# Self-attention over image positions added to a 1x1 convolution

A Trainium2 kernel in raw Bass, and a series of changes to it. Each change is traced through the code, then its result is given.

For each image the kernel first projects eight 512-column chunks of `x` into keys, queries, values (with `wv` and `wf1T` folded together) and a convolution, then attends over eight blocks of 512 queries, each block taking 16 pairs of key tiles. The tensor engine multiplies high and low float32r halves into PSUM tensors `ps_s`, `ps_m` and `ps_o`; the scalar engine makes most high halves and the exponentials, and the vector engine makes the low halves, the maxima, the reciprocals and most scaling. The gpsimd engine sums `probs` into `acc` and adds the scaled result `o_raw` to `conv` (the vector engine does so for the very last block), which the sync queue stores. The negated maximum enters the scores through two extra rows of `queries` against rows of ones in `keys`. Hand-overs between engines are ordered by counting semaphores, whose awaited values in the main loops are computed from the image, block, chunk and pair numbers.

## The inputs

The reference program's inputs, by name, type and shape:

~~~text
x: float32 [4, 256, 64, 64]
L0_conv_Wq: float32 [32, 256]
L0_conv_bq: float32 [32]
L0_conv_Wk: float32 [32, 256]
L0_conv_bk: float32 [32]
L0_conv_Wv: float32 [256, 256]
L0_conv_bv: float32 [256]
L0_conv_gamma: float32 []
L0_conv_Wf: float32 [256, 512]
L0_conv_bf: float32 [256]
~~~

## The kernel

This version passes the check below.

~~~python
import concourse.bass as bass
from concourse import mybir
from contextlib import ExitStack
F32 = mybir.dt.float32
F32R = mybir.dt.float32r
ALU = mybir.AluOpType
ACT = mybir.ActivationFunctionType
AX_X = mybir.AxisListType.X
P = 128
W = 512
def attention_conv(nc, x, wkqT, wv, wf1T, wf2T, vectors, out):
    IMAGES, C_IN, N = x.shape
    CK = wkqT.shape[1] // 2
    VECTORS = vectors.shape[1]
    KT = C_IN // P
    CHUNKS = N // W
    JT = N // P
    PAIRS = JT // 2
    QT = W // P
    JC = W // P
    MAXMM = QT * CHUNKS
    R3 = 3 * CK
    RM = R3 + 2
    SCALE = float(CK) ** -0.5
    LAST = CHUNKS - 1
    PB = 4
    FIN_SLOT = 11
    IP = 4
    assert C_IN == KT * P == 2 * P and R3 == 96 and CHUNKS == 8 and PAIRS == 16
    x_v = x.rearrange("b (k p) n -> b p k n", p=P)
    out_v = out.rearrange("b (k p) n -> b p k n", p=P)
    with ExitStack() as ctx:
        def sb(name, shape, dt):
            return ctx.enter_context(nc.sbuf_tensor(name, shape, dt))
        def sem(name):
            return ctx.enter_context(nc.semaphore(name))
        keys = sb("keys", [RM, N], F32R)
        queries = sb("queries", [RM, N], F32R)
        q_stat = sb("q_stat", [R3, W], F32R)
        val_hi = sb("val_hi", [P, JT, C_IN], F32R)
        val_lo = sb("val_lo", [P, JT, C_IN], F32R)
        conv = sb("conv", [P, KT, N], F32)
        xf = sb("xf", [P, 2, KT, W], F32)
        probs = sb("probs", [P, PB, 2, W], F32)
        hi = sb("hi", [P, 2, 2, W], F32R)
        lo = sb("lo", [P, 2, 2, W], F32R)
        acc = sb("acc", [P, 2, W], F32)
        acc_sum = sb("acc_sum", [P, W], F32)
        acc_hi = sb("acc_hi", [P, W], F32R)
        acc_lo = sb("acc_lo", [P, W], F32R)
        o_raw = sb("o_raw", [P, KT, W], F32)
        part_max = sb("part_max", [P, QT, CHUNKS], F32)
        cols = sb("cols", [P, QT, RM], F32R)
        inv_sum = sb("inv_sum", [P, W], F32)
        neg_max = sb("neg_max", [P, QT, 1], F32)
        wvf_hi = sb("wvf_hi", [P, KT, C_IN], F32R)
        wvf_lo = sb("wvf_lo", [P, KT, C_IN], F32R)
        wf2_hi = sb("wf2_hi", [P, KT, C_IN], F32R)
        wf2_lo = sb("wf2_lo", [P, KT, C_IN], F32R)
        wkq_hi = sb("wkq_hi", [P, KT, 4, CK], F32R)
        wkq_lo = sb("wkq_lo", [P, KT, 4, CK], F32R)
        kq = sb("kq", [P, W], F32R)
        place_k = sb("place_k", [P, R3], F32R)
        place_q = sb("place_q", [P, R3], F32R)
        ident = sb("ident", [P, P], F32R)
        ones = sb("ones", [P, P], F32R)
        vec = sb("vec", [P, VECTORS], F32)
        bv_c, bf_c, gam = vec[:, 0:KT], vec[:, KT:2 * KT], vec[:, 2 * KT:2 * KT + 1]
        bkq = vec[:, 2 * KT + 1:2 * KT + 2]
        bias = sb("bias", [P, KT], F32)
        raw = conv[:, 0, :]
        wv_raw = raw[:, 0:512].rearrange("p (k n) -> p k n", k=KT)
        wf1_raw = raw[:, 512:1024].rearrange("p (k n) -> p k n", k=KT)
        wf2_raw = raw[:, 1024:1536].rearrange("p (k n) -> p k n", k=KT)
        wkq_raw = raw[:, 1536:1536 + KT * 2 * CK].rearrange("p (k n) -> p k n", k=KT)
        id_raw = raw[:, 1792:1920]
        ps_s = ctx.enter_context(nc.psum_tensor("ps_s", [P, 4, W], F32))
        ps_m = ctx.enter_context(nc.psum_tensor("ps_m", [P, 2, W], F32))
        ps_o = ctx.enter_context(nc.psum_tensor("ps_o", [P, KT, W], F32))
        wkq_loaded, wvf_loaded, wf2_loaded = sem("wkq_loaded"), sem("wvf_loaded"), sem("wf2_loaded")
        vec_loaded = sem("vec_loaded")
        id_zeroed = sem("id_zeroed")
        id_made = sem("id_made")
        wkq_hi_done, wf2_hi_done = sem("wkq_hi_done"), sem("wf2_hi_done")
        wkq_split, wf2_split = sem("wkq_split"), sem("wf2_split")
        w_split = sem("w_split")
        wvf_ready = sem("wvf_ready")
        wvf_hi_done = sem("wvf_hi_done")
        consts_done = sem("consts_done")
        x_loaded = [sem(f"x_loaded{i}") for i in range(2)]
        x_hi_done = sem("x_hi_done")
        x_split = sem("x_split")
        kq_ready, kq_hi_done, kq_split = sem("kq_ready"), sem("kq_hi_done"), sem("kq_split")
        k_placed, q_placed, k_out, q_out = sem("k_placed"), sem("q_placed"), sem("k_out"), sem("q_out")
        conv_ready, conv_done = sem("conv_ready"), sem("conv_done")
        v_ready, v_hi_done, v_free = sem("v_ready"), sem("v_hi_done"), sem("v_free")
        q_stat_ready = sem("q_stat_ready")
        m_ready, m_free = sem("m_ready"), sem("m_free")
        neg_max_done, cols_hi_done, cols_ready = sem("neg_max_done"), sem("cols_hi_done"), sem("cols_ready")
        rows_ready, max_rows_copied = sem("rows_ready"), sem("max_rows_copied")
        s_ready, probs_done, exp_done = sem("s_ready"), sem("probs_done"), sem("exp_done")
        p_hi_done, p_lo_done, pv_done = sem("p_hi_done"), sem("p_lo_done"), sem("pv_done")
        acc_done, acc_folded = sem("acc_done"), sem("acc_folded")
        acc_hi_done, acc_lo_done = sem("acc_hi_done"), sem("acc_lo_done")
        sums0_ready = sem("sums0_ready")
        sums_ready, inv_done, last_sums_copied = sem("sums_ready"), sem("inv_done"), sem("last_sums_copied")
        o_copied0, o_copied1, o_raw_free = sem("o_copied0"), sem("o_copied1"), sem("o_raw_free")
        o_scaled, finished = sem("o_scaled"), sem("finished")
        stored = [sem(f"stored{i}") for i in range(CHUNKS)]
        def span(n):
            return bass.ds(n * W, W)
        def snap(eng, value):
            return value if isinstance(value, int) else eng.snap(value)
        def images(eng, project, attend, finish_last):
            def project_image(b, first):
                project(b, 0, 0, None if first else 0, False)
                project(b, 0, 1, None if first else 1, False)
                with eng.Fori(1, CHUNKS // 2 - 1) as c2:
                    project(b, c2, 0, None, False)
                    project(b, c2, 1, None, False)
                project(b, CHUNKS // 2 - 1, 0, None, False)
                project(b, CHUNKS // 2 - 1, 1, None, True)
            def attend_image(b, last_image):
                attend(b, 0, True, False, last_image)
                with eng.Fori(1, LAST) as n:
                    attend(b, n, False, False, last_image)
                attend(b, LAST, False, True, last_image)
            project_image(0, True)
            with eng.Fori(0, IMAGES - 1) as b:
                attend_image(b, False)
                project_image(b + 1, False)
            attend_image(IMAGES - 1, True)
            finish_last(IMAGES * CHUNKS)
        block = ctx.enter_context(nc.Block())
        @block.sync
        def _(sp):
            def load(b, c):
                sp.dma_start(xf[:, c % 2], x_v[bass.ds(b, 1), :, :, c * W:(c + 1) * W].rearrange(
                    "b p k n -> p (b k) n")).then_inc(x_loaded[c % 2], 16)
            def store(b, n):
                sp.wait_ge(finished, b * CHUNKS + (n + 2))
                sp.dma_start(out_v[bass.ds(b, 1), :, :, n * W:(n + 1) * W].rearrange("b p k n -> p (b k) n"),
                             conv[:, :, n * W:(n + 1) * W]).then_inc(stored[n], 16)
            for c in range(CHUNKS):
                if c >= 2:
                    sp.wait_ge(x_split, c - 1)
                load(0, c)
                if c == 0:
                    sp.dma_start(vec[:], vectors).then_inc(vec_loaded, 16)
                    sp.dma_start(wf2_raw, wf2T.rearrange("(k p) n -> p k n", p=P)).then_inc(wf2_loaded, 16)
                    sp.dma_start(wv_raw, wv.rearrange("(k p) n -> p k n", p=P)).then_inc(wvf_loaded, 16)
                    sp.dma_start(wf1_raw, wf1T.rearrange("(k p) n -> p k n", p=P)).then_inc(wvf_loaded, 16)
            with sp.Fori(0, IMAGES - 1) as b:
                stores = {0: (0, 1), 2: range(2, LAST), LAST: (LAST,)}
                for c in range(CHUNKS):
                    for n in stores.get(c, ()):
                        store(b, n)
                    sp.wait_ge(x_split, b * CHUNKS + (CHUNKS + c - 1))
                    sp.wait_ge(stored[c], b * 16 + 16)
                    load(b + 1, c)
            for n in range(CHUNKS):
                store(IMAGES - 1, n)
            for n in range(CHUNKS):
                sp.wait_ge(stored[n], 16 * IMAGES)
        @block.tensor
        def _(pe):
            def fold_weights():
                pe.wait_ge(wvf_loaded, 32)
                pe.wait_ge(vec_loaded, 16)
                for ct in range(KT):
                    for k in range(KT):
                        nc.tensor.matmul(ps_o[:, ct, 0:C_IN], wv_raw[:, k, ct * P:(ct + 1) * P], wf1_raw[:, k, :],
                                         start=(k == 0), stop=(k == KT - 1))
                for ot in range(KT):
                    for k in range(KT):
                        last = nc.tensor.matmul(ps_m[:, ot, 0:1], wf1_raw[:, k, ot * P:(ot + 1) * P], bv_c[:, k:k + 1],
                                                start=(k == 0), stop=(k == KT - 1))
                last.then_inc(wvf_ready, 1)
            def product3(dst, a_hi, a_lo, b_hi, b_lo, halfway=None):
                terms = [(a, b, k) for k in range(KT) for a, b in ((a_hi, b_hi), (a_hi, b_lo), (a_lo, b_hi))]
                for i, (a, b, k) in enumerate(terms):
                    if i == len(terms) // 2 and halfway:
                        halfway()
                    last = nc.tensor.matmul(dst, a(k), b(k), start=(i == 0), stop=(i == len(terms) - 1))
                return last
            def max_scores(B, k):
                i, c = k % QT, k // QT
                pe.wait_ge(m_free, B * MAXMM + k + 1)
                nc.tensor.matmul(ps_m[:, k % 2], q_stat[:, i * P:(i + 1) * P], keys[0:R3, c * W:(c + 1) * W],
                                 start=True, stop=True).then_inc(m_ready, 1)
            def project(b, c2, p, finishing, last_chunk):
                c = c2 * 2 + p
                C = snap(pe, b * CHUNKS + c)
                xh = lambda k: hi[:, p, k, :]
                xl = lambda k: lo[:, p, k, :]
                def project_kq():
                    product3(ps_s[:, 0], lambda k: wkq_hi[:, k], lambda k: wkq_lo[:, k], xh, xl).then_inc(kq_ready, 1)
                def place_kq():
                    pe.wait_ge(kq_split, C + 1)
                    nc.tensor.matmul(ps_s[0:R3, 0], place_k[:], kq[:], start=True, stop=True).then_inc(k_placed, 1)
                    nc.tensor.matmul(ps_s[0:R3, 1], place_q[:], kq[:], start=True, stop=True).then_inc(q_placed, 1)
                def convolve(ot, halfway=None):
                    product3(ps_s[:, 2 + ot], lambda k: wf2_hi[:, k, ot * P:(ot + 1) * P],
                             lambda k: wf2_lo[:, k, ot * P:(ot + 1) * P], xh, xl, halfway).then_inc(conv_ready, 1)
                def project_values(j):
                    if j % 2 == 0:
                        pe.wait_ge(v_free, C * 2 + (j // 2 + 1))
                    last = product3(ps_o[:, j // 2, (j % 2) * C_IN:(j % 2 + 1) * C_IN],
                                    lambda k: hi[:, p, k, j * P:(j + 1) * P], lambda k: lo[:, p, k, j * P:(j + 1) * P],
                                    lambda k: wvf_hi[:, k], lambda k: wvf_lo[:, k])
                    if j % 2:
                        last.then_inc(v_ready, 1)
                def max_scores_0(j):
                    if j == 0:
                        pe.wait_ge(k_out, C + 1)
                        pe.wait_ge(q_stat_ready, b * (CHUNKS + 1) + 1)
                    pe.wait_ge(m_free, b * (CHUNKS * MAXMM) + (c * QT + (j + 1)))
                    nc.tensor.matmul(ps_m[:, j % 2], q_stat[:, j * P:(j + 1) * P], keys[0:R3, span(c)],
                                     start=True, stop=True).then_inc(m_ready, 1)
                pe.wait_ge(x_split, C + 1)
                if last_chunk:
                    project_kq()
                    convolve(0)
                    convolve(1, place_kq)
                    max_scores_0(0)
                    max_scores_0(1)
                    project_values(0)
                    max_scores_0(2)
                    max_scores_0(3)
                    project_values(1)
                    project_values(2)
                    turn_columns(b * CHUNKS)
                    project_values(3)
                    pe.wait_ge(q_out, C + 1)
                    pe.wait_ge(max_rows_copied, b * CHUNKS + 1)
                    scores(0, 0)
                    pe.wait_ge(conv_done, C * 2 + 2)
                    scores(0, 1)
                    return
                very_first = isinstance(C, int) and C == 0
                if very_first:
                    pe.wait_ge(wkq_split, 1)
                project_kq()
                if very_first:
                    fold_weights()
                    pe.wait_ge(wf2_split, 1)
                convolve(0)
                if finishing == 0:
                    sum_probs(b * CHUNKS)
                convolve(1, place_kq)
                if very_first:
                    pe.wait_ge(w_split, 1)
                    pe.wait_ge(consts_done, 1)
                if finishing == 0:
                    pe.wait_ge(o_copied0, b * CHUNKS)
                    pe.wait_ge(o_copied1, b * CHUNKS)
                for j in range(JC):
                    project_values(j)
                    if j == JC - 1:
                        pe.wait_ge(q_out, C + 1)
                        pe.wait_ge(conv_done, C * 2 + 2)
                    if j == 1 and finishing == 0:
                        pe.wait_ge(last_sums_copied, b)
                    max_scores_0(j)
            def turn_columns(B):
                pe.wait_ge(cols_ready, B + 1)
                for i in range(QT):
                    last = nc.tensor.matmul(ps_m[0:RM, 0, i * P:(i + 1) * P], cols[:, i, :], ident[:],
                                            start=True, stop=True)
                last.then_inc(rows_ready, 1)
            def sum_probs(B):
                pe.wait_ge(acc_lo_done, B)
                nc.tensor.matmul(ps_m[:, 1], ones[:], acc_hi[:], start=True, stop=False)
                nc.tensor.matmul(ps_m[:, 1], ones[:], acc_lo[:], start=False, stop=True).then_inc(sums_ready, 1)
            def scores(n, t):
                for h in range(2):
                    j = 2 * t + h
                    last = nc.tensor.matmul(ps_s[:, 2 * (t % 2) + h], keys[:, j * P:(j + 1) * P], queries[:, span(n)],
                                            start=True, stop=True)
                last.then_inc(s_ready, 1)
            def attend(b, n, first, last_block, last_image):
                B = snap(pe, b * CHUNKS + n)
                for t in range(PAIRS):
                    if not first and t == FIN_SLOT:
                        if not last_block:
                            pe.wait_ge(m_free, B * MAXMM + (2 * MAXMM + 2))
                        sum_probs(B)
                    if t == FIN_SLOT + 1 and not last_block:
                        turn_columns(B + 1)
                    if not first and t == FIN_SLOT + 4:
                        pe.wait_ge(inv_done, B * IP)
                    lead = {c: [(v, hi, h, c) for h in range(2) for v in (val_hi, val_lo)] for c in range(KT)}
                    trail = {c: [(val_hi, lo, h, c) for h in range(2)] for c in range(KT)}
                    if t < PAIRS - 1:
                        terms = lead[0] + lead[1] + trail[0] + trail[1]
                    else:
                        terms = lead[0] + trail[0] + lead[1] + trail[1]
                    after_lead = max(i for i, term in enumerate(terms) if term[1] is hi) + 1
                    if t == 0 and not last_block:
                        pe.wait_ge(q_stat_ready, b * (CHUNKS + 1) + (n + 2))
                        max_scores(B + 1, 0)
                        max_scores(B + 1, 1)
                    pe.wait_ge(p_hi_done, B * PAIRS + (t + 1))
                    if t == 0 and first:
                        pe.wait_ge(v_free, b * (2 * CHUNKS) + (2 * CHUNKS + 2))
                    elif t == 0:
                        pe.wait_ge(o_copied0, B)
                    for i, (v, p, h, c) in enumerate(terms):
                        if p is lo and terms[i - 1][1] is hi:
                            pe.wait_ge(p_lo_done, B * PAIRS + (t + 1))
                        if i == after_lead:
                            if t < PAIRS - 2:
                                scores(n, t + 2)
                            elif not last_block:
                                if t == PAIRS - 2:
                                    pe.wait_ge(max_rows_copied, B + 2)
                                scores(n + 1, t + 2 - PAIRS)
                        if t == 0 and i == len(lead[0]) and not first:
                            pe.wait_ge(o_copied1, B)
                        last = nc.tensor.matmul(ps_o[:, c], v[:, 2 * t + h, c * P:(c + 1) * P], p[:, t % 2, h, :],
                                                start=(t == 0 and i in (0, len(lead[0]))),
                                                stop=(t == PAIRS - 1 and i in (5, 11)))
                        if t == PAIRS - 1 and i == 5:
                            last.then_inc(sums0_ready, 1)
                        if i == len(terms) - 1:
                            last.then_inc(pv_done, 1)
                        k = 3 * t + i // 4
                        if not last_block and i % 4 == 1 and k < MAXMM and k > 1:
                            max_scores(B + 1, k)
            def finish_last(B):
                sum_probs(B)
            images(pe, project, attend, finish_last)
        @block.scalar
        def _(act):
            act.dma_start(wkq_raw, wkqT.rearrange("(k p) n -> p k n", p=P)).then_inc(wkq_loaded, 16)
            act.wait_ge(id_made, 1)
            nc.scalar.activation(inv_sum[:, 0:1], id_raw[:, 0:1], ACT.Exp)
            act.wait_ge(wkq_loaded, 16)
            nc.scalar.activation(wkq_hi[:].rearrange("p k (r u) c -> p k r (u c)", r=2),
                                 wkq_raw.unsqueeze(2).broadcast_to((P, KT, 2, 2 * CK)), ACT.Copy).then_inc(wkq_hi_done, 1)
            def split_x(C, p, k, reused):
                act.wait_ge(x_loaded[p], k * 16)
                if reused:
                    act.wait_ge(v_ready, C * 2 - 2)
                nc.scalar.activation(hi[:, p], xf[:, p], ACT.Copy).then_inc(x_hi_done, 1)
            def project(b, c2, p, finishing, last_chunk):
                c = c2 * 2 + p
                C = snap(act, b * CHUNKS + c)
                if isinstance(C, int) and C == 0:
                    split_x(0, 0, 1, False)
                    act.wait_ge(wf2_loaded, 16)
                    nc.scalar.activation(wf2_hi[:], wf2_raw, ACT.Copy).then_inc(wf2_hi_done, 1)
                if finishing == 0:
                    split_acc(b * CHUNKS)
                act.wait_ge(kq_ready, C + 1)
                if isinstance(C, int) and C == 0:
                    act.wait_ge(vec_loaded, 16)
                nc.scalar.activation(kq[:], ps_s[:, 0], ACT.Identity, bias=bkq).then_inc(kq_hi_done, 1)
                if isinstance(C, int) and C == 0:
                    act.wait_ge(wvf_ready, 1)
                    nc.scalar.activation(wvf_hi[:], ps_o[:, :, 0:C_IN], ACT.Copy).then_inc(wvf_hi_done, 1)
                    act.wait_ge(w_split, 1)
                def keys_out():
                    act.wait_ge(k_placed, C + 1)
                    nc.scalar.activation(keys[0:R3, span(c)], ps_s[0:R3, 0], ACT.Copy).then_inc(k_out, 1)
                def queries_out():
                    act.wait_ge(q_placed, C + 1)
                    nc.scalar.activation(queries[0:R3, span(c)], ps_s[0:R3, 1], ACT.Copy).then_inc(q_out, 1)
                def conv_out(ot):
                    act.wait_ge(conv_ready, C * 2 + (ot + 1))
                    nc.scalar.activation(conv[:, ot, span(c)], ps_s[:, 2 + ot], ACT.Identity,
                                         bias=bias[:, ot:ot + 1]).then_inc(conv_done, 1)
                if finishing == 0:
                    act.wait_ge(sums_ready, b * CHUNKS)
                    nc.scalar.activation(inv_sum[:], ps_m[:, 1], ACT.Copy).then_inc(last_sums_copied, 1)
                if last_chunk:
                    conv_out(0)
                    keys_out()
                    queries_out()
                    conv_out(1)
                else:
                    if finishing == 0:
                        act.wait_ge(pv_done, b * (CHUNKS * PAIRS))
                    split_x(C + 1, 1 - p, b * (CHUNKS // 2) + (c2 + p) + 1, not (isinstance(c, int) and c == 0))
                    conv_out(0)
                    keys_out()
                    queries_out()
                    conv_out(1)
                for h in range(2):
                    act.wait_ge(v_ready, C * 2 + (h + 1))
                    nc.scalar.activation(val_hi[:, bass.ds(c * JC + 2 * h, 2), :],
                                         ps_o[:, h].rearrange("p (j c) -> p j c", j=2), ACT.Copy).then_inc(v_hi_done, 1)
                if last_chunk:
                    B = b * CHUNKS
                    act.wait_ge(s_ready, B * PAIRS + 1)
                    nc.scalar.activation(hi[:, 0], ps_s[:, 0:2], ACT.Exp, scale=SCALE).then_inc(p_hi_done, 1)
                    nc.scalar.activation(probs[:, 0], ps_s[:, 0:2], ACT.Exp, scale=SCALE).then_inc(probs_done, 1)
                    act.sem_inc(exp_done, 1)
                    exp(b * CHUNKS, 1, None)
            def exp(B, t, pool_count):
                banks = ps_s[:, 2 * (t % 2):2 * (t % 2) + 2]
                act.wait_ge(s_ready, B * PAIRS + (t + 1))
                nc.scalar.activation(hi[:, t % 2], banks, ACT.Exp, scale=SCALE).then_inc(p_hi_done, 1)
                if pool_count is not None:
                    act.wait_ge(acc_done, pool_count)
                nc.scalar.activation(probs[:, t % PB], banks, ACT.Exp, scale=SCALE).then_inc(probs_done, 1)
                nc.scalar.activation(banks, banks, ACT.Exp, scale=SCALE).then_inc(exp_done, 1)
            def added(B, t):
                return B * (PAIRS - 1) + max(t, 1)
            def copy_sums(B):
                act.wait_ge(sums0_ready, B)
                act.wait_ge(finished, B)
                nc.scalar.activation(o_raw[:, 0], ps_o[:, 0], ACT.Identity, scale=gam).then_inc(o_copied0, 1)
            def split_acc(B):
                act.wait_ge(acc_folded, B)
                nc.scalar.activation(acc_hi[:], acc_sum[:], ACT.Copy).then_inc(acc_hi_done, 1)
            def attend(b, n, first, last_block, last_image):
                B = snap(act, b * CHUNKS + n)
                for t in range(PAIRS):
                    if t == 2 and not first:
                        split_acc(B)
                    if t == PAIRS - 1:
                        if last_block and not last_image:
                            act.wait_ge(pv_done, B * PAIRS + (PAIRS - 1))
                            split_x(B + 1, 0, b * (CHUNKS // 2) + (CHUNKS // 2 + 1), False)
                        copy_sums(B + 1)
                    ahead = t + 2
                    if ahead < PB:
                        exp(B, ahead, None if first else B * (PAIRS - 1) + (ahead + 1 - PB))
                    elif ahead < PAIRS:
                        exp(B, ahead, added(B, ahead - PB))
                    elif not last_block:
                        exp(B + 1, ahead - PAIRS, added(B, ahead - PB))
            images(act, project, attend, split_acc)
        @block.vector
        def _(dve):
            nc.vector.memset(ones[:].bitcast(F32), 1.0)
            nc.vector.memset(cols[:].bitcast(F32), 0.0)
            dve.wait_ge(wkq_hi_done, 1)
            nc.vector.tensor_tensor(wkq_lo[:].rearrange("p k (r u) c -> p k r (u c)", r=2),
                                    wkq_raw.unsqueeze(2).broadcast_to((P, KT, 2, 2 * CK)),
                                    wkq_hi[:].bitcast(F32).rearrange("p k (r u) c -> p k r (u c)", r=2),
                                    ALU.subtract).then_inc(wkq_split, 1)
            def setup_constants():
                dve.wait_ge(id_made, 1)
                nc.vector.tensor_copy(ident[:], id_raw)
                for g, (from_k, from_q) in enumerate([(0, 1), (0, 3), (2, 1)]):
                    s = slice(g * CK, (g + 1) * CK)
                    nc.vector.tensor_copy(place_k[:, s], id_raw[:, from_k * CK:(from_k + 1) * CK])
                    nc.vector.tensor_copy(place_q[:, s], id_raw[:, from_q * CK:(from_q + 1) * CK])
            def setup_wf2():
                dve.wait_ge(wf2_hi_done, 1)
                nc.vector.tensor_tensor(wf2_lo[:], wf2_raw, wf2_hi[:].bitcast(F32), ALU.subtract).then_inc(wf2_split, 1)
            def setup_values():
                dve.wait_ge(wvf_hi_done, 1)
                nc.vector.tensor_tensor(wvf_lo[:], ps_o[:, :, 0:C_IN], wvf_hi[:].bitcast(F32), ALU.subtract)
                nc.vector.scalar_tensor_tensor(bias[:], ps_m[:, :, 0], gam, bf_c, ALU.mult, ALU.add).then_inc(w_split, 1)
            dve.sem_inc(v_free, 2)
            dve.sem_inc(m_free, 2)
            def split_x(C, p):
                dve.wait_ge(x_hi_done, C + 1)
                nc.vector.tensor_tensor(lo[:, p], xf[:, p], hi[:, p].bitcast(F32), ALU.subtract).then_inc(x_split, 1)
            def chunk_max(B, i, c):
                dve.wait_ge(m_ready, B * MAXMM + (c * QT + (i + 1)))
                nc.vector.reduce_max(part_max[:, i, bass.ds(c, 1)], ps_m[:, i % 2], AX_X).then_inc(m_free, 1)
            def project(b, c2, p, finishing, last_chunk):
                c = c2 * 2 + p
                C = snap(dve, b * CHUNKS + c)
                def kq_lo():
                    dve.wait_ge(kq_hi_done, C + 1)
                    tail = kq[2 * CK:4 * CK]
                    nc.vector.scalar_tensor_tensor(tail, ps_s[2 * CK:4 * CK, 0], bkq[2 * CK:4 * CK], tail.bitcast(F32),
                                                   ALU.add, ALU.subtract).then_inc(kq_split, 1)
                def values_lo(h):
                    dve.wait_ge(v_hi_done, C * 2 + (h + 1))
                    split_v(c, h)
                if last_chunk:
                    kq_lo()
                    chunk_max(b * CHUNKS, 0, c)
                    chunk_max(b * CHUNKS, 1, c)
                    chunk_max(b * CHUNKS, 2, c)
                    chunk_max(b * CHUNKS, 3, c)
                    max_columns(b * CHUNKS)
                    values_lo(0)
                    copy_max_rows(b * CHUNKS, 0)
                    set_q_stat(1)
                    values_lo(1)
                    dve.wait_ge(probs_done, b * CHUNKS * PAIRS + 1)
                    nc.vector.tensor_tensor(lo[:, 0], probs[:, 0], hi[:, 0].bitcast(F32), ALU.subtract).then_inc(p_lo_done, 1)
                    return
                if isinstance(C, int) and C == 0:
                    split_x(0, 0)
                    setup_wf2()
                    setup_constants()
                if finishing == 0:
                    copy_sums(b * CHUNKS)
                    split_acc(b * CHUNKS)
                kq_lo()
                if isinstance(C, int) and C == 0:
                    setup_values()
                if isinstance(c, int) and c == 0:
                    dve.wait_ge(q_out, C + 1)
                    set_q_stat(0)
                split_x(C + 1, 1 - p)
                chunk_max(b * CHUNKS, 0, c)
                chunk_max(b * CHUNKS, 1, c)
                if finishing is not None:
                    invert_copied_sums(b, 2 * finishing)
                values_lo(0)
                chunk_max(b * CHUNKS, 2, c)
                if finishing is not None:
                    invert_copied_sums(b, 2 * finishing + 1)
                chunk_max(b * CHUNKS, 3, c)
                values_lo(1)
            def split_v(c, h):
                j2 = bass.ds(c * JC + 2 * h, 2)
                nc.vector.tensor_tensor(val_lo[:, j2, :], ps_o[:, h].rearrange("p (j c) -> p j c", j=2),
                                        val_hi[:, j2, :].bitcast(F32), ALU.subtract).then_inc(v_free, 1)
            def split_p(B, t):
                dve.wait_ge(exp_done, B * PAIRS + (t + 1))
                nc.vector.tensor_tensor(lo[:, t % 2], ps_s[:, 2 * (t % 2):2 * (t % 2) + 2],
                                        hi[:, t % 2].bitcast(F32), ALU.subtract).then_inc(p_lo_done, 1)
            def split_acc(B):
                dve.wait_ge(acc_hi_done, B)
                nc.vector.tensor_tensor(acc_lo[:], acc_sum[:], acc_hi[:].bitcast(F32), ALU.subtract).then_inc(acc_lo_done, 1)
            def set_q_stat(n):
                nc.vector.tensor_copy(q_stat[:], queries[0:R3, span(n)].bitcast(F32)).then_inc(q_stat_ready, 1)
            def max_columns(B):
                dve.wait_ge(m_free, B * MAXMM + (MAXMM + 2))
                nc.vector.tensor_reduce(neg_max[:], part_max[:], AX_X, ALU.max, negate=True).then_inc(neg_max_done, 1)
                dve.wait_ge(neg_max_done, B + 1)
                nc.vector.tensor_copy(cols[:, :, R3:R3 + 1], neg_max[:]).then_inc(cols_hi_done, 1)
                dve.wait_ge(cols_hi_done, B + 1)
                nc.vector.tensor_tensor(cols[:, :, R3 + 1:R3 + 2], neg_max[:], cols[:, :, R3:R3 + 1].bitcast(F32),
                                        ALU.subtract).then_inc(cols_ready, 1)
            def invert_copied_sums(b, i):
                dve.wait_ge(last_sums_copied, b)
                s = slice(i * (W // IP), (i + 1) * (W // IP))
                nc.vector.reciprocal(inv_sum[:, s], inv_sum[:, s]).then_inc(inv_done, 1)
            def invert_sums(B, parts):
                dve.wait_ge(sums_ready, B)
                for i in parts:
                    s = slice(i * (W // IP), (i + 1) * (W // IP))
                    nc.vector.reciprocal(inv_sum[:, s], ps_m[:, 1, s]).then_inc(inv_done, 1)
            def copy_max_rows(B, n):
                dve.wait_ge(rows_ready, B + 1)
                nc.vector.tensor_copy(queries[R3:RM, span(n)], ps_m[R3:RM, 0]).then_inc(max_rows_copied, 1)
            def scale_sums(B):
                dve.wait_ge(o_copied0, B)
                dve.wait_ge(o_copied1, B)
                dve.wait_ge(inv_done, B * IP)
                nc.vector.tensor_tensor(o_raw[:], o_raw[:], inv_sum[:].unsqueeze(1).broadcast_to((P, KT, W)),
                                        ALU.mult).then_inc(o_scaled, 1)
            def copy_sums(B):
                dve.wait_ge(pv_done, B * PAIRS)
                dve.wait_ge(finished, B)
                nc.vector.tensor_scalar(o_raw[:, 1], ps_o[:, 1], gam, None, ALU.mult).then_inc(o_copied1, 1)
            def attend(b, n, first, last_block, last_image):
                B = snap(dve, b * CHUNKS + n)
                for t in range(PAIRS):
                    if t == 0 and not first:
                        copy_sums(B)
                    if t == FIN_SLOT and not last_block:
                        max_columns(B + 1)
                    if t == FIN_SLOT and not first:
                        invert_sums(B, range(0, 2))
                    if t == FIN_SLOT + 1 and not last_block:
                        copy_max_rows(B + 1, n + 1)
                    if t == FIN_SLOT + 1 and not first:
                        invert_sums(B, range(2, 3))
                    if t == FIN_SLOT + 2 and not first:
                        invert_sums(B, range(3, 4))
                        scale_sums(B)
                    if t == PAIRS - 1 and not last_block:
                        set_q_stat((n + 2) % CHUNKS)
                    ks = [k for k in (3 * t, 3 * t + 1, 3 * t + 2) if k < MAXMM and not last_block]
                    for k in ks[:2]:
                        chunk_max(B + 1, k % QT, k // QT)
                    if t < PAIRS - 1 or not last_block:
                        if t > 0 or not first:
                            dve.wait_ge(pv_done, B * PAIRS + t)
                        split_p(B, t + 1)
                    for k in ks[2:]:
                        chunk_max(B + 1, k % QT, k // QT)
                    if t == 2 and not first:
                        split_acc(B)
                    if t == PAIRS - 1 and last_block and not last_image:
                        split_x(B + 1, 0)
            def finish_last(B):
                copy_sums(B)
                split_acc(B)
                invert_sums(B, range(IP))
                scale_sums(B)
                dve.wait_ge(o_scaled, B)
                dve.wait_ge(finished, B)
                nc.vector.tensor_tensor(conv[:, :, span(LAST)], conv[:, :, span(LAST)], o_raw[:],
                                        ALU.add).then_inc(finished, 1)
            images(dve, project, attend, finish_last)
        @block.gpsimd
        def _(pool):
            nc.gpsimd.memset(id_raw, 0.0).then_inc(id_zeroed, 1)
            pool.wait_ge(id_zeroed, 1)
            nc.gpsimd.affine_select(out=id_raw, in_=id_raw, compare_op=ALU.not_equal, fill=1.0, base=0,
                                    pattern=[[-1, P]], channel_multiplier=1).then_inc(id_made, 1)
            pool.wait_ge(id_made, 1)
            nc.gpsimd.memset(keys[R3:RM, :].bitcast(F32), 1.0).then_inc(consts_done, 1)
            pool.sem_inc(finished, 1)
            def add(B, t):
                pool.wait_ge(probs_done, B * PAIRS + (t + 1))
                if t == 1:
                    nc.gpsimd.tensor_tensor(acc[:], probs[:, 0], probs[:, 1], ALU.add).then_inc(acc_done, 1)
                else:
                    pool.wait_ge(acc_done, B * (PAIRS - 1) + (t - 1))
                    nc.gpsimd.tensor_tensor(acc[:], acc[:], probs[:, t % PB], ALU.add).then_inc(acc_done, 1)
            def finish(B, n):
                pool.wait_ge(o_scaled, B)
                nc.gpsimd.tensor_tensor(conv[:, :, span(n)], conv[:, :, span(n)], o_raw[:], ALU.add).then_inc(finished, 1)
            def project(b, c2, p, finishing, last_chunk):
                if finishing == 0:
                    B = b * CHUNKS
                    pool.wait_ge(o_copied0, B)
                    pool.wait_ge(o_copied1, B)
                    pool.wait_ge(inv_done, B * IP)
                    nc.gpsimd.tensor_tensor(o_raw[:], o_raw[:], inv_sum[:].unsqueeze(1).broadcast_to((P, KT, W)),
                                            ALU.mult).then_inc(o_scaled, 1)
                    finish(B, LAST)
            def attend(b, n, first, last_block, last_image):
                B = snap(pool, b * CHUNKS + n)
                if first:
                    add(B, 1)
                for t in range(PAIRS):
                    if t == FIN_SLOT + 2 and not first:
                        finish(B, n - 1)
                    if t == PAIRS - 2:
                        pool.wait_ge(acc_done, B * (PAIRS - 1) + (PAIRS - 1))
                        nc.gpsimd.tensor_tensor(acc_sum[:], acc[:, 0], acc[:, 1], ALU.add).then_inc(acc_folded, 1)
                    if t < PAIRS - 2:
                        add(B, t + 2)
                    elif not last_block and t == PAIRS - 1:
                        pool.wait_ge(acc_folded, B + 1)
                        add(B + 1, 1)
            images(pool, project, attend, lambda B: None)
def kernel(**inputs):
    import numpy as np
    import concourse.bacc as bacc
    from concourse.bass_utils import run_bass_kernel_spmd
    x = np.asarray(inputs["x"])
    images, c, h, w = x.shape
    arg = {name.removeprefix("L0_conv_"): np.asarray(a) for name, a in inputs.items()}
    vectors = np.zeros((P, 2 * (c // P) + 2), np.float32)
    vectors[:, 0:c // P] = arg["bv"].reshape(-1, P).T
    vectors[:, c // P:2 * (c // P)] = arg["bf"].reshape(-1, P).T
    vectors[:, -2] = arg["gamma"]
    vectors[:, -1] = np.concatenate([arg["bk"], arg["bq"], arg["bk"], arg["bq"]])
    arrays = {
        "x": x.reshape(images, c, h * w),
        "wkqT": np.concatenate([arg["Wk"], arg["Wq"]]).T,
        "wv": arg["Wv"],
        "wf1T": arg["Wf"][:, :c].T, "wf2T": arg["Wf"][:, c:].T,
        "vectors": vectors,
    }
    arrays = {name: np.ascontiguousarray(a) for name, a in arrays.items()}
    nc = bacc.Bacc("TRN2", target_bir_lowering=False, num_devices=1)
    args = [nc.dram_tensor(name, a.shape, mybir.dt.from_np(a.dtype), kind="ExternalInput").ap()
            for name, a in arrays.items()]
    out = nc.dram_tensor("out", (images, c, h * w), F32, kind="ExternalOutput").ap()
    attention_conv(nc, *args, out)
    result = run_bass_kernel_spmd(nc, [arrays], core_ids=[0])
    return result.results[0]["out"].reshape(images, c, h, w)
~~~

## The check

Each version is built for the chip and then run in the instruction-level simulator with its race detector on. The run must end, and the outputs must be finite and agree with the reference within bounds. A version can fail by a data race (a PSUM bank conflict among them), a semaphore race, a deadlock, NaN or inf, wrong values, a read of memory that it has not written, or a refusal by the build. The simulator fills memory that was never written with NaN and refuses most reads of bytes that still belong to an earlier tile.

## Change 1, to the kernel above

~~~diff
--- before.py
+++ after.py
@@ -147,9 +147,6 @@
                 load(0, c)
                 if c == 0:
                     sp.dma_start(vec[:], vectors).then_inc(vec_loaded, 16)
-                    sp.dma_start(wf2_raw, wf2T.rearrange("(k p) n -> p k n", p=P)).then_inc(wf2_loaded, 16)
-                    sp.dma_start(wv_raw, wv.rearrange("(k p) n -> p k n", p=P)).then_inc(wvf_loaded, 16)
-                    sp.dma_start(wf1_raw, wf1T.rearrange("(k p) n -> p k n", p=P)).then_inc(wvf_loaded, 16)
             with sp.Fori(0, IMAGES - 1) as b:
                 stores = {0: (0, 1), 2: range(2, LAST), LAST: (LAST,)}
                 for c in range(CHUNKS):
@@ -250,7 +247,6 @@
                 convolve(1, place_kq)
                 if very_first:
                     pe.wait_ge(w_split, 1)
-                    pe.wait_ge(consts_done, 1)
                 if finishing == 0:
                     pe.wait_ge(o_copied0, b * CHUNKS)
                     pe.wait_ge(o_copied1, b * CHUNKS)
@@ -333,6 +329,9 @@
         @block.scalar
         def _(act):
             act.dma_start(wkq_raw, wkqT.rearrange("(k p) n -> p k n", p=P)).then_inc(wkq_loaded, 16)
+            act.dma_start(wv_raw, wv.rearrange("(k p) n -> p k n", p=P)).then_inc(wvf_loaded, 16)
+            act.dma_start(wf1_raw, wf1T.rearrange("(k p) n -> p k n", p=P)).then_inc(wvf_loaded, 16)
+            act.dma_start(wf2_raw, wf2T.rearrange("(k p) n -> p k n", p=P)).then_inc(wf2_loaded, 16)
             act.wait_ge(id_made, 1)
             nc.scalar.activation(inv_sum[:, 0:1], id_raw[:, 0:1], ACT.Exp)
             act.wait_ge(wkq_loaded, 16)
@@ -363,9 +362,6 @@
                 def keys_out():
                     act.wait_ge(k_placed, C + 1)
                     nc.scalar.activation(keys[0:R3, span(c)], ps_s[0:R3, 0], ACT.Copy).then_inc(k_out, 1)
-                def queries_out():
-                    act.wait_ge(q_placed, C + 1)
-                    nc.scalar.activation(queries[0:R3, span(c)], ps_s[0:R3, 1], ACT.Copy).then_inc(q_out, 1)
                 def conv_out(ot):
                     act.wait_ge(conv_ready, C * 2 + (ot + 1))
                     nc.scalar.activation(conv[:, ot, span(c)], ps_s[:, 2 + ot], ACT.Identity,
@@ -376,7 +372,6 @@
                 if last_chunk:
                     conv_out(0)
                     keys_out()
-                    queries_out()
                     conv_out(1)
                 else:
                     if finishing == 0:
@@ -384,7 +379,6 @@
                     split_x(C + 1, 1 - p, b * (CHUNKS // 2) + (c2 + p) + 1, not (isinstance(c, int) and c == 0))
                     conv_out(0)
                     keys_out()
-                    queries_out()
                     conv_out(1)
                 for h in range(2):
                     act.wait_ge(v_ready, C * 2 + (h + 1))
@@ -434,8 +428,6 @@
             images(act, project, attend, split_acc)
         @block.vector
         def _(dve):
-            nc.vector.memset(ones[:].bitcast(F32), 1.0)
-            nc.vector.memset(cols[:].bitcast(F32), 0.0)
             dve.wait_ge(wkq_hi_done, 1)
             nc.vector.tensor_tensor(wkq_lo[:].rearrange("p k (r u) c -> p k r (u c)", r=2),
                                     wkq_raw.unsqueeze(2).broadcast_to((P, KT, 2, 2 * CK)),
@@ -448,6 +440,9 @@
                     s = slice(g * CK, (g + 1) * CK)
                     nc.vector.tensor_copy(place_k[:, s], id_raw[:, from_k * CK:(from_k + 1) * CK])
                     nc.vector.tensor_copy(place_q[:, s], id_raw[:, from_q * CK:(from_q + 1) * CK])
+                nc.vector.memset(ones[:].bitcast(F32), 1.0)
+                nc.vector.memset(cols[:].bitcast(F32), 0.0)
+                nc.vector.memset(keys[R3:RM, :].bitcast(F32), 1.0)
             def setup_wf2():
                 dve.wait_ge(wf2_hi_done, 1)
                 nc.vector.tensor_tensor(wf2_lo[:], wf2_raw, wf2_hi[:].bitcast(F32), ALU.subtract).then_inc(wf2_split, 1)
@@ -471,11 +466,15 @@
                     tail = kq[2 * CK:4 * CK]
                     nc.vector.scalar_tensor_tensor(tail, ps_s[2 * CK:4 * CK, 0], bkq[2 * CK:4 * CK], tail.bitcast(F32),
                                                    ALU.add, ALU.subtract).then_inc(kq_split, 1)
+                def queries_out():
+                    dve.wait_ge(q_placed, C + 1)
+                    nc.vector.tensor_copy(queries[0:R3, span(c)], ps_s[0:R3, 1]).then_inc(q_out, 1)
                 def values_lo(h):
                     dve.wait_ge(v_hi_done, C * 2 + (h + 1))
                     split_v(c, h)
                 if last_chunk:
                     kq_lo()
+                    queries_out()
                     chunk_max(b * CHUNKS, 0, c)
                     chunk_max(b * CHUNKS, 1, c)
                     chunk_max(b * CHUNKS, 2, c)
@@ -498,6 +497,7 @@
                 kq_lo()
                 if isinstance(C, int) and C == 0:
                     setup_values()
+                queries_out()
                 if isinstance(c, int) and c == 0:
                     dve.wait_ge(q_out, C + 1)
                     set_q_stat(0)
@@ -602,8 +602,6 @@
             pool.wait_ge(id_zeroed, 1)
             nc.gpsimd.affine_select(out=id_raw, in_=id_raw, compare_op=ALU.not_equal, fill=1.0, base=0,
                                     pattern=[[-1, P]], channel_multiplier=1).then_inc(id_made, 1)
-            pool.wait_ge(id_made, 1)
-            nc.gpsimd.memset(keys[R3:RM, :].bitcast(F32), 1.0).then_inc(consts_done, 1)
             pool.sem_inc(finished, 1)
             def add(B, t):
                 pool.wait_ge(probs_done, B * PAIRS + (t + 1))
~~~

The change issues the three weight loads from the scalar queue, moves `queries_out` to the vector engine, and moves the constant memsets into `setup_constants`, dropping `consts_done`. Two things are to be checked: whether `w_split` orders the memsets of `ones`, `cols` and `keys[R3:RM]` before the tensor engine reads them, and whether `queries_out` can raise `q_out` for every chunk without a circular wait.

In chunk 0 the vector engine issues `setup_constants()` with the three memsets, then `kq_lo()`, then `setup_values()`, whose last instruction carries `.then_inc(w_split, 1)`. The op that carries `w_split` comes later in the vector engine's queue than the memsets, its increment fires at its completion, and the kernel before the change already had `ones` and `cols` behind a later `w_split` for the tensor engine. The tensor engine passes `pe.wait_ge(w_split, 1)` before `project_values(0)`. Its reads of `ones` in `sum_probs`, `cols` in `turn_columns` and all 98 rows of `keys` in `scores` come later, while `max_scores_0` reads `keys[0:R3]` only. `w_split` covers all three.

`queries_out` waits for `q_placed` at `C + 1`, which `place_kq` raises after `kq_split` at `C + 1`. In both branches `kq_lo()` precedes `queries_out()`. In chunk 0 `setup_values()` lies between and needs `wvf_hi_done`, fed by `fold_weights()`, which the tensor engine issues before `place_kq`. Each chunk thus raises `q_out` once, with no circle.

The moved loads give `wvf_loaded` 2 x 16 = 32 and `wf2_loaded` 16, the counts awaited.

Verdict: it passes the check.

Result: the version passed the check.

## Change 2, on top of change 1

~~~diff
--- before.py
+++ after.py
@@ -332,8 +332,6 @@
             act.dma_start(wv_raw, wv.rearrange("(k p) n -> p k n", p=P)).then_inc(wvf_loaded, 16)
             act.dma_start(wf1_raw, wf1T.rearrange("(k p) n -> p k n", p=P)).then_inc(wvf_loaded, 16)
             act.dma_start(wf2_raw, wf2T.rearrange("(k p) n -> p k n", p=P)).then_inc(wf2_loaded, 16)
-            act.wait_ge(id_made, 1)
-            nc.scalar.activation(inv_sum[:, 0:1], id_raw[:, 0:1], ACT.Exp)
             act.wait_ge(wkq_loaded, 16)
             nc.scalar.activation(wkq_hi[:].rearrange("p k (r u) c -> p k r (u c)", r=2),
                                  wkq_raw.unsqueeze(2).broadcast_to((P, KT, 2, 2 * CK)), ACT.Copy).then_inc(wkq_hi_done, 1)
@@ -385,11 +383,7 @@
                     nc.scalar.activation(val_hi[:, bass.ds(c * JC + 2 * h, 2), :],
                                          ps_o[:, h].rearrange("p (j c) -> p j c", j=2), ACT.Copy).then_inc(v_hi_done, 1)
                 if last_chunk:
-                    B = b * CHUNKS
-                    act.wait_ge(s_ready, B * PAIRS + 1)
-                    nc.scalar.activation(hi[:, 0], ps_s[:, 0:2], ACT.Exp, scale=SCALE).then_inc(p_hi_done, 1)
-                    nc.scalar.activation(probs[:, 0], ps_s[:, 0:2], ACT.Exp, scale=SCALE).then_inc(probs_done, 1)
-                    act.sem_inc(exp_done, 1)
+                    exp(b * CHUNKS, 0, None)
                     exp(b * CHUNKS, 1, None)
             def exp(B, t, pool_count):
                 banks = ps_s[:, 2 * (t % 2):2 * (t % 2) + 2]
@@ -404,7 +398,7 @@
             def copy_sums(B):
                 act.wait_ge(sums0_ready, B)
                 act.wait_ge(finished, B)
-                nc.scalar.activation(o_raw[:, 0], ps_o[:, 0], ACT.Identity, scale=gam).then_inc(o_copied0, 1)
+                nc.scalar.activation(o_raw[:, 0], ps_o[:, 0], ACT.Copy).then_inc(o_copied0, 1)
             def split_acc(B):
                 act.wait_ge(acc_folded, B)
                 nc.scalar.activation(acc_hi[:], acc_sum[:], ACT.Copy).then_inc(acc_hi_done, 1)
@@ -480,12 +474,11 @@
                     chunk_max(b * CHUNKS, 2, c)
                     chunk_max(b * CHUNKS, 3, c)
                     max_columns(b * CHUNKS)
-                    values_lo(0)
                     copy_max_rows(b * CHUNKS, 0)
                     set_q_stat(1)
+                    values_lo(0)
                     values_lo(1)
-                    dve.wait_ge(probs_done, b * CHUNKS * PAIRS + 1)
-                    nc.vector.tensor_tensor(lo[:, 0], probs[:, 0], hi[:, 0].bitcast(F32), ALU.subtract).then_inc(p_lo_done, 1)
+                    split_p(b * CHUNKS, 0)
                     return
                 if isinstance(C, int) and C == 0:
                     split_x(0, 0)
@@ -512,6 +505,8 @@
                     invert_copied_sums(b, 2 * finishing + 1)
                 chunk_max(b * CHUNKS, 3, c)
                 values_lo(1)
+                if finishing == 1:
+                    scale_sums(b * CHUNKS)
             def split_v(c, h):
                 j2 = bass.ds(c * JC + 2 * h, 2)
                 nc.vector.tensor_tensor(val_lo[:, j2, :], ps_o[:, h].rearrange("p (j c) -> p j c", j=2),
@@ -549,12 +544,13 @@
                 dve.wait_ge(o_copied0, B)
                 dve.wait_ge(o_copied1, B)
                 dve.wait_ge(inv_done, B * IP)
-                nc.vector.tensor_tensor(o_raw[:], o_raw[:], inv_sum[:].unsqueeze(1).broadcast_to((P, KT, W)),
-                                        ALU.mult).then_inc(o_scaled, 1)
+                nc.vector.scalar_tensor_tensor(o_raw[:], o_raw[:], gam[:, 0:1],
+                                               inv_sum[:].unsqueeze(1).broadcast_to((P, KT, W)),
+                                               ALU.mult, ALU.mult).then_inc(o_scaled, 1)
             def copy_sums(B):
                 dve.wait_ge(pv_done, B * PAIRS)
                 dve.wait_ge(finished, B)
-                nc.vector.tensor_scalar(o_raw[:, 1], ps_o[:, 1], gam, None, ALU.mult).then_inc(o_copied1, 1)
+                nc.vector.tensor_copy(o_raw[:, 1], ps_o[:, 1]).then_inc(o_copied1, 1)
             def attend(b, n, first, last_block, last_image):
                 B = snap(dve, b * CHUNKS + n)
                 for t in range(PAIRS):
@@ -591,10 +587,6 @@
                 split_acc(B)
                 invert_sums(B, range(IP))
                 scale_sums(B)
-                dve.wait_ge(o_scaled, B)
-                dve.wait_ge(finished, B)
-                nc.vector.tensor_tensor(conv[:, :, span(LAST)], conv[:, :, span(LAST)], o_raw[:],
-                                        ALU.add).then_inc(finished, 1)
             images(dve, project, attend, finish_last)
         @block.gpsimd
         def _(pool):
@@ -615,13 +607,7 @@
                 nc.gpsimd.tensor_tensor(conv[:, :, span(n)], conv[:, :, span(n)], o_raw[:], ALU.add).then_inc(finished, 1)
             def project(b, c2, p, finishing, last_chunk):
                 if finishing == 0:
-                    B = b * CHUNKS
-                    pool.wait_ge(o_copied0, B)
-                    pool.wait_ge(o_copied1, B)
-                    pool.wait_ge(inv_done, B * IP)
-                    nc.gpsimd.tensor_tensor(o_raw[:], o_raw[:], inv_sum[:].unsqueeze(1).broadcast_to((P, KT, W)),
-                                            ALU.mult).then_inc(o_scaled, 1)
-                    finish(B, LAST)
+                    finish(b * CHUNKS, LAST)
             def attend(b, n, first, last_block, last_image):
                 B = snap(pool, b * CHUNKS + n)
                 if first:
@@ -637,7 +623,7 @@
                     elif not last_block and t == PAIRS - 1:
                         pool.wait_ge(acc_folded, B + 1)
                         add(B + 1, 1)
-            images(pool, project, attend, lambda B: None)
+            images(pool, project, attend, lambda B: finish(B, LAST))
 def kernel(**inputs):
     import numpy as np
     import concourse.bacc as bacc
~~~

The change moves the `gam` factor into `scale_sums`, leaves `LAST`'s scaling to vector and its addition to gpsimd, uses `exp` and `split_p` for the first pair, and puts `copy_max_rows` before `values_lo(0)`. Two things are to be checked: whether `rows_ready` can be reached without the `v_free` increment of `values_lo(0)`, and whether every block's `o_raw` is scaled by `gam` once before `finish`.

`copy_max_rows(b * CHUNKS, 0)` waits for `rows_ready`, raised by `turn_columns`. Ahead of it the tensor engine issues `project_values(2)`, which waits for `v_free` at `C * 2 + (j // 2 + 1)`, that is 2C + 2. The seed of 2 and two increments from each of the C earlier chunks make 2C + 2, so the increment from `values_lo(0)` is not needed. `turn_columns` also waits for `cols_ready`, raised by `max_columns`, which precedes `copy_max_rows`.

Both halves now enter `o_raw` plain, through `ACT.Copy` and `tensor_copy`, and `scale_sums` multiplies both by `gam` and `inv_sum`. It runs in the following block's `attend` for blocks 0 to 6, and for `LAST` under `finishing == 1` or in `finish_last`: eight per image. Under `finishing == 1` all four `inv_done` parts are already issued, two per chunk, so `B * IP` is reached. `finish` waits for `o_scaled` at `B` before adding, so each block gets `gam` once.

For the first pair, `split_p` waits for `exp_done` from the in-place write, and its `p_lo_done` gates `scores(n, 2)`.

Verdict: it passes the check.

Result: the version passed the check.

## Change 3, on top of change 1

~~~diff
--- before.py
+++ after.py
@@ -305,6 +305,8 @@
                         if p is lo and terms[i - 1][1] is hi:
                             pe.wait_ge(p_lo_done, B * PAIRS + (t + 1))
                         if i == after_lead:
+                            if t == 0 and first:
+                                pe.wait_ge(probs_done, B * PAIRS + 1)
                             if t < PAIRS - 2:
                                 scores(n, t + 2)
                             elif not last_block:
@@ -388,8 +390,9 @@
                     B = b * CHUNKS
                     act.wait_ge(s_ready, B * PAIRS + 1)
                     nc.scalar.activation(hi[:, 0], ps_s[:, 0:2], ACT.Exp, scale=SCALE).then_inc(p_hi_done, 1)
-                    nc.scalar.activation(probs[:, 0], ps_s[:, 0:2], ACT.Exp, scale=SCALE).then_inc(probs_done, 1)
-                    act.sem_inc(exp_done, 1)
+                    nc.scalar.activation(ps_s[:, 0:2], ps_s[:, 0:2], ACT.Exp, scale=SCALE).then_inc(exp_done, 1)
+                    act.wait_ge(exp_done, B * PAIRS + 1)
+                    nc.scalar.activation(probs[:, 0], ps_s[:, 0:2], ACT.Copy).then_inc(probs_done, 1)
                     exp(b * CHUNKS, 1, None)
             def exp(B, t, pool_count):
                 banks = ps_s[:, 2 * (t % 2):2 * (t % 2) + 2]
~~~

The change exponentiates an image's first `ps_s[:, 0:2]` in place, copies it into `probs[:, 0]`, and adds a tensor-engine wait on `probs_done`. Two things are to be checked: whether the copy reads `ps_s[:, 0:2]` after the in-place write and before `scores(n, 2)` overwrites it, and whether `exp_done` and `probs_done` reach each awaited count with the data in place.

The scalar engine exponentiates `ps_s[:, 0:2]` in place with `.then_inc(exp_done, 1)`, passes `act.wait_ge(exp_done, B * PAIRS + 1)`, then copies to `probs[:, 0]` with `.then_inc(probs_done, 1)`. Earlier blocks leave `exp_done` at 16B, so the awaited count is the in-place write's own completion. On the tensor engine `scores(n, 2)` stands at `after_lead`, term 8 of slot 0. It follows the wait on `p_lo_done` and the added `pe.wait_ge(probs_done, B * PAIRS + 1)`, which the copy's completion satisfies. The copy therefore reads between the two writes.

The in-place write takes over the increment of `act.sem_inc(exp_done, 1)`, so a block still gives 16, and `split_p(B, 1)` finds 16B + 2 after `exp(b * CHUNKS, 1, None)`. For `probs_done`, the vector subtraction asks for 16B + 1 and reads `probs[:, 0]` and `hi[:, 0]`, both in SBUF, so it stays off banks 0 and 1. `add(B, 1)` on gpsimd asks for 16B + 2, when both tiles are complete. Apart from the in-place write's own `exp_done`, the changed scalar instructions wait for `s_ready` at 16B + 1, raised by `scores(0, 0)` earlier in the tensor queue, so the new waits close no circle.

Verdict: it passes the check.

Result: the version passed the check.

## Change 4, on top of change 1

~~~diff
--- before.py
+++ after.py
@@ -404,7 +404,7 @@
             def copy_sums(B):
                 act.wait_ge(sums0_ready, B)
                 act.wait_ge(finished, B)
-                nc.scalar.activation(o_raw[:, 0], ps_o[:, 0], ACT.Identity, scale=gam).then_inc(o_copied0, 1)
+                nc.scalar.activation(o_raw[:, 0], ps_o[:, 0], ACT.Copy).then_inc(o_copied0, 1)
             def split_acc(B):
                 act.wait_ge(acc_folded, B)
                 nc.scalar.activation(acc_hi[:], acc_sum[:], ACT.Copy).then_inc(acc_hi_done, 1)
~~~

The change makes the scalar engine's `copy_sums` move `ps_o[:, 0]` into `o_raw[:, 0]` with `ACT.Copy` and no `scale=gam`. Two things are to be checked: whether both halves of `o_raw` are multiplied by `gam` exactly once before they are added to `conv`, and whether `o_copied0` still marks the end of the read of `ps_o[:, 0]` for each block.

The vector engine's `copy_sums` writes half 1 as `nc.vector.tensor_scalar(o_raw[:, 1], ps_o[:, 1], gam, None, ALU.mult)`, which applies `gam` once. The scalar engine now writes half 0 with `ACT.Copy`, which applies nothing. Downstream, `scale_sums` multiplies `o_raw[:]` by `inv_sum` alone, and so does the gpsimd product under `finishing == 0`; `finish` and `finish_last` then add `o_raw` to `conv`. Half 0 is multiplied by `gam` zero times and half 1 once. By the `"b (k p) n -> b p k n"` view, half 0 is channels 0 to 127. Those channels receive the attention term with weight 1 where `arg["gamma"]` belongs, in all eight blocks of every image.

`o_copied0` still sits on the instruction that reads `ps_o[:, 0]`, behind the waits on `sums0_ready` and `finished` at `B`. The tensor engine waits for it at `B` before the first term of slot 0 of the next block, and before `project_values` under `finishing == 0`. Each block raises it once, so the ordering holds and no read is torn.

The outputs are finite, but half the channels carry the wrong attention weight.

Verdict: it gives wrong values.

Result: the version gave wrong values.

~~~text
output 0 (4, 256, 64, 64): relative error 5.389e+00 (under 2e-2 is asked for); farthest at (3, 35, 41, 24): -13.850749015808105 for -0.414023220539093
~~~
